# A change to a kernel

A Trainium2 kernel in raw Bass. Each change is traced through the code before it is run; then its result is given, and at the end why.

## The inputs

From the reference program:

~~~python
kernel_name = 'mk_gnn_resnorm_d4_gnn_r32_eda0b3'
~~~

The reference program's inputs, by name, type and shape:

~~~text
x: float32 [3125, 64]
src: int32 [100000]
dst: int32 [100000]
edge_attr_16: float32 [100000, 16]
edge_attr_64: float32 [100000, 64]
edge_attr_9: float32 [100000, 9]
edge_type_64: int32 [100000]
edge_weight1: float32 [100000, 1]
L0_gnn_W_l: float32 [64, 64]
L0_gnn_b_l: float32 [64]
L0_gnn_W_r: float32 [64, 64]
L0_gnn_b_r: float32 [64]
L0_gnn_W_e: float32 [16, 64]
L0_gnn_att: float32 [4, 16]
L0_gnn_bias: float32 [64]
L0_gnn_gamma: float32 [64]
L0_gnn_beta: float32 [64]
L1_gnn_Wq: float32 [64, 128]
L1_gnn_Cqk: float32 [64, 9, 128]
L1_gnn_Cv: float32 [64, 9, 128]
L1_gnn_k_w1: float32 [64, 64]
L1_gnn_k_b1: float32 [64]
L1_gnn_k_w2: float32 [64, 128]
L1_gnn_k_b2: float32 [128]
L1_gnn_v_w1: float32 [64, 64]
L1_gnn_v_b1: float32 [64]
L1_gnn_v_w2: float32 [64, 128]
L1_gnn_v_b2: float32 [128]
L1_gnn_W_out: float32 [128, 64]
L1_gnn_W_self: float32 [64, 64]
L1_gnn_gamma: float32 [64]
L1_gnn_beta: float32 [64]
L2_gnn_Wq: float32 [64, 64]
L2_gnn_bq: float32 [64]
L2_gnn_Wk: float32 [64, 64]
L2_gnn_bk: float32 [64]
L2_gnn_Wv: float32 [64, 64]
L2_gnn_bv: float32 [64]
L2_gnn_Wo: float32 [64, 64]
L2_gnn_bo: float32 [64]
L2_gnn_Wf: float32 [64, 64]
L2_gnn_bf: float32 [64]
L2_gnn_gamma: float32 [64]
L2_gnn_beta: float32 [64]
L3_gnn_basis: float32 [64, 64, 64]
L3_gnn_comp: float32 [64, 64]
L3_gnn_bias: float32 [64]
L3_gnn_res_w: float32 [64, 64]
L3_gnn_res_b: float32 [64]
L3_gnn_gamma: float32 [64]
L3_gnn_beta: float32 [64]
~~~

## The kernel

This version passes the check below. Parts that the changes do not touch are left out, as marked.

~~~python
import concourse.bass as bass
from concourse import mybir
from contextlib import ExitStack
F32 = mybir.dt.float32
I32 = mybir.dt.int32
BF16 = mybir.dt.bfloat16
F32R = mybir.dt.float32r
ALU = mybir.AluOpType
ACT = mybir.ActivationFunctionType
AX = mybir.AxisListType
NODES, EDGES, D = 3125, 100000, 64
P = 128
# ... lines 13 to 16 left out
J = 784
NCH = J // C
EPAD = P * J
RELS = 64
SH = 9
# ... lines 22 to 27 left out
assert NP * K == NODES and NCH % 2 == 0 and EPAD >= EDGES
# ... lines 29 to 39 left out
def graph_kernel(nc, x, dst_shifted, src, ea16, ea64t, ea9, etype, ew, w64, we, cfix, w2, b1, b2, wout, vecs, basis,
# ... lines 41 to 60 left out
    with top:
# ... lines 62 to 88 left out
        def phase_semaphore(name):
            sem = nc.alloc_semaphore(unique(name))
# ... lines 91 to 105 left out
            def wait(self, back=0):
                self.eng.wait_ge(self.sem, self.base + (self.n - back))
# ... lines 108 to 110 left out
        def chunks(eng, step, peeled=2):
            for t in range(peeled):
                step(t, t // 2, t % 2, t == 0, False)
            with eng.Fori(peeled // 2, NCH // 2 - 1) as n:
                step(n * 2, n, 0, False, False)
                step(n * 2 + 1, n, 1, False, False)
            step(NCH - 2, NCH // 2 - 1, 0, False, False)
            step(NCH - 1, NCH // 2 - 1, 1, False, True)
        def wait(eng, sem, value):
            if not isinstance(value, int) or value > 0:
                eng.wait_ge(sem, value)
                if eng is nc.sync and not isinstance(value, int):
                    eng.sem_inc(parked, 1)
# ... lines 124 to 133 left out
        with ExitStack() as ctx:
# ... lines 135 to 156 left out
            with nc.Block() as block:
# ... lines 158 to 213 left out
                def _(v):
# ... lines 215 to 223 left out
                    for half in range(2):
                        ks = slice(13 * half, 13 * half + 13)
# ... lines 226 to 485 left out
        def before(n, b):
            return n - (1 - b)
        class Edges:
# ... lines 489 to 579 left out
            def gathers(self, pool):
                def step(t, n, b, first, last):
# ... lines 582 to 585 left out
                    for c in range(C):
                        for g, (tab, _, which) in enumerate(self.tables):
                            pool.indirect_dma_start(
                                out=self.G[g][b][:, c, :], out_offset=None, in_=tab,
                                in_offset=bass.IndirectOffsetOnAxis(ap=self.IDX[which][b][:, c:c + 1], axis=0),
# ... lines 591 to 692 left out
            def drain_stores(self, act):
                for b in range(2):
                    wait(act, self.stored[b], NCH // 2 * 16)
        def edges_0(src_ap):
            with ExitStack() as ctx:
# ... lines 698 to 703 left out
                WKV = e.pair("WKV", [P, C, 256])
# ... lines 705 to 720 left out
                with nc.Block() as block:
                    @block.sync
                    def _(sp):
# ... lines 724 to 738 left out
                        def store_weights(t, n, b):
                            wait(sp, wkv_out, t * 4 + 4)
                            sp.dma_start(row_view(wkv_tab, t), WKV[b][:, :, :]).then_inc(wkv_stored[b], 16)
# ... lines 742 to 755 left out
                        for b in range(2):
                            store_weights(NCH - 2 + b, NCH // 2 - 1, b)
                        for b in range(2):
                            wait(sp, wkv_stored[b], NCH // 2 * 16)
                        wait(sp, spread_q_zeroed, NCH * 16)
# ... lines 761 to 812 left out
                    def _(act):
# ... lines 814 to 828 left out
                        def take_weights(t, n, b, early):
                            if not early:
                                wait(act, wkv_stored[b], n * 16)
                            for cc in range(4):
                                wait(act, wkv_done, t * 4 + (cc + 1))
                                nc.scalar.activation(WKV[b][:, 2 * cc:2 * cc + 2, :].rearrange("p c n -> p (c n)"),
# ... lines 835 to 969 left out
        def edges_1(src_ap):
            with ExitStack() as ctx:
                e = Edges(ctx, 1, [(x1_tab, 64, "src")], {"src": src_ap})
                S9, WKV = e.pair("S9", [P, C, SH + 1]), e.pair("WKV", [P, C, 256])
# ... lines 974 to 982 left out
                RW = e.pair("RW", [P, C, 256])
# ... lines 984 to 986 left out
                COLS = [e.bank(f"COLS{i}") for i in range(4)]
                xs_ready, staged, evacuated, split = (e.sem("xs_ready"), e.sem("staged"), e.sem("evacuated"),
                                                      e.sem("split"))
                col_done, col_used = e.sem("col_done"), e.sem("col_used")
# ... lines 991 to 997 left out
                with nc.Block() as block:
                    @block.sync
                    def _(sp):
# ... lines 1001 to 1005 left out
                        def step(t, n, b, first, last):
# ... lines 1007 to 1009 left out
                            if not first:
                                wait(sp, col_used, t * 4 - 4)
                            sp.dma_start(WKV[b][:, :, :], row_view(wkv_tab, t)).then_inc(wkv_in[b], 16)
# ... lines 1013 to 1018 left out
                    def _(pool):
# ... lines 1020 to 1024 left out
                        def ask(t, n, b):
                            wait(pool, wkv_in[b], (n + 1) * 16)
                            wait(pool, q_expanded, t + 1)
                            nc.gpsimd.tensor_tensor(WKV[b][:, :, 0:128], WKV[b][:, :, 0:128], Q[b][:, :, :], ALU.mult)\
                              .then_inc(asked, 1)
                        def messages(t, n, b):
                            wait(pool, e.exps_ready, t + 1)
                            wait(pool, col_used, t * 4 + 4)
                            wait(pool, e.scanned, t)
                            nc.gpsimd.tensor_tensor(
                                e.MSG[:, 0:128, 1:1 + C].rearrange("p (h c) j -> p h c j", c=CH),
                                RW[b][:, :, 128:256].rearrange("p j (h c) -> p h c j", c=CH),
                                e.EX[b][:, 1, :, :].unsqueeze(2).to_broadcast([P, 8, CH, C]), ALU.mult)\
                              .then_inc(weighted, 1)
                        def step(t, n, b, first, last):
# ... lines 1040 to 1055 left out
                            if not first:
                                ask(t - 1, before(n, b), 1 - b)
                        chunks(pool, step, 4)
                        messages(NCH - 4, NCH // 2 - 2, 0)
                        ask(NCH - 1, NCH // 2 - 1, 1)
                        for t in range(NCH - 3, NCH):
                            messages(t, t // 2, t % 2)
                    @block.tensor
                    def _(pe):
# ... lines 1065 to 1082 left out
                        def column(t, b, h, c, first):
                            which = 2 * h + c // 2
                            if c == 0:
                                wait(pe, evacuated, t * 10 + (5 * h + WHOLE))
                            if c % 2 == 0 and not first:
                                wait(pe, col_used, t * 4 + (which - 3))
                            edges_ = slice(c * P, (c + 1) * P)
                            acc = COLS[which][:, (c % 2) * 256:(c % 2 + 1) * 256]
# ... lines 1091 to 1093 left out
                                wait(pe, split, (t * 2 + (h + 1)) * (5 - WHOLE))
                            for k in range(5 - WHOLE):
                                hi = XHI[h][:, k, edges_]
                                nc.tensor.matmul(acc, hi, CHI[:, k, :], start=(WHOLE + k == 0), stop=False)
                                last = nc.tensor.matmul(acc, hi, CLO[:, k, :], start=False, stop=(k == 4 - WHOLE))
                                if k < 4 - WHOLE:
                                    nc.tensor.matmul(acc, XLO[h][:, k, edges_], CHI[:, k, :], start=False,
                                                     stop=False)
                            if c % 2 == 1:
                                last.then_inc(col_done, 1)
                        def half_step(t, b, h, first, column_before):
                            wait(pe, xs_ready, t * 2 + (h + 1))
                            turn(t, b, h, 0, first)
                            turn(t, b, h, 1, first)
                            column_before(0)
                            turn(t, b, h, 2, first)
                            turn(t, b, h, 3, first)
                            column_before(1)
                            turn(t, b, h, 4, first)
                            column_before(2)
                            column_before(3)
                        def step(t, n, b, first, last):
                            if first:
                                half_step(0, 0, 0, True, lambda c: None)
                            else:
                                half_step(t, b, 0, False,
                                          lambda c: column(t - 1, 1 - b, 1, c, isinstance(t, int) and t == 1))
                            half_step(t, b, 1, first, lambda c: column(t, b, 0, c, first))
                        chunks(pe, step)
                        for c in range(4):
                            column(NCH - 1, 1, 1, c, False)
                    @block.scalar
                    def _(act):
                        wait(act, e.ready, e.N_READY)
                        def evacuate(t, b, h, first):
                            if not first:
                                wait(act, col_done, t * 4 - (2 if h == 0 else 0))
                            for k in range(5):
                                wait(act, staged, t * 10 + (5 * h + k + 1))
                                nc.scalar.activation(XF[h][:, k, :] if k < WHOLE else XHI[h][:, k - WHOLE, :],
                                                     RING[ring(h, k, b)][:, :], ACT.Copy).then_inc(evacuated, 1)
                        def step(t, n, b, first, last):
                            evacuate(t, b, 0, first)
                            evacuate(t, b, 1, first)
                            if not isinstance(t, int) or t >= 2:
                                e.store_rows(act, t - 2, n - 1, b, isinstance(t, int) and t < 4)
                            if not first:
                                e.factors(act, t - 1, before(n, b), 1 - b, isinstance(t, int) and t == 1)
                        chunks(act, step, 4)
                        e.store_rows(act, NCH - 2, NCH // 2 - 1, 0, False)
                        e.factors(act, NCH - 1, NCH // 2 - 1, 1, False)
                        e.store_rows(act, NCH - 1, NCH // 2 - 1, 1, False)
                        e.drain_stores(act)
                    @block.vector
                    def _(v):
                        wait(v, e.ready, e.N_READY)
                        wait(v, w_in, 16 * 3)
                        nc.vector.tensor_copy(CHI[:, :, :], CF[:, WHOLE:5, :]).then_inc(rounded, 1)
                        wait(v, rounded, 1)
                        nc.vector.tensor_tensor(CLO[:, :, :], CF[:, WHOLE:5, :], CHI[:, :, :].bitcast(F32),
                                                ALU.subtract).then_inc(c_split, 1)
                        def outer(t, n, b, first, half):
                            if half == 0:
                                wait(v, e.rows_in[0][b], (n + 1) * (16 * C))
                                wait(v, e.attr_in[b], (n + 1) * 16)
                            if not first:
                                wait(v, staged, t * 10 - (5 if half == 0 else 0))
                            j = slice(4 * half, 4 * half + 4)
                            nc.vector.tensor_tensor(
                                XS[:, j, :, :],
                                e.G[0][b][:, j, :].unsqueeze(2).to_broadcast([P, 4, SH + 1, 64]),
                                S9[b][:, j, :].unsqueeze(3).to_broadcast([P, 4, SH + 1, 64]), ALU.mult)\
                              .then_inc(xs_ready, 1)
                        def lows(t, b, h, first):
                            if not first:
                                wait(v, col_done, t * 4 - (2 if h == 0 else 0))
                            for k in range(WHOLE, 5):
                                rows = slice(0, P) if k < 4 else slice(64, P)
                                hi = XHI[h][rows, k - WHOLE, :]
                                wait(v, evacuated, t * 10 + (5 * h + k + 1))
# ... lines 1174 to 1188 stand in the diff
                                wait(v, first_q_in, 16)
                            wait(v, q_in[b], (n + 1) * 16)
                            wait(v, here, t * 2 + 2)
                            row = FIRST_Q[:, :] if first else Q[1 - b][:, C - 1, :]
                            for j in range(C):
                                ins = nc.vector.scalar_tensor_tensor(out=Q[b][:, j, :], in0=row,
                                                                     scalar=SAME_HERE[b][:, j:j + 1],
                                                                     in1=Q[b][:, j, :], op0=ALU.mult, op1=ALU.add)
                                row = Q[b][:, j, :]
                                if j < C - 1:
                                    st.then(ins)
                            ins.then_inc(q_expanded, 1)
                        def logits(t, n, b, first):
                            st = Steps(v, e.a_steps, t * 6)
                            wait(v, col_used, (t + 1) * 4)
                            if not first:
                                wait(v, e.args_ready, t)
                            e.breaks(st, t)
                            st.do(nc.vector.tensor_reduce(e.LG[:, :, 1:1 + C].rearrange("p h j -> p j h"),
                                                          RW[b][:, :, 0:128].rearrange("p j (h c) -> p j h c", c=CH),
                                                          AX.X, ALU.add))
                            e.maxima(v, st, t, n, b, first)
                            assert st.n == 6, st.n
                        def sums(t, n, b, first):
                            st = Steps(v, e.b_steps, t * 2)
                            wait(v, e.decays_ready, t * 2 + 2)
                            wait(v, e.scanned, t)
                            st.do(nc.vector.tensor_copy(e.MSG[:, 128:136, 1:1 + C], e.EX[b][:, 1, :, :]))
                            st.do(nc.vector.tensor_copy(e.MSG[:, :, 0:1], SC[1 - b][:, :, C:C + 1]))
                            wait(v, weighted, t + 1)
                            st.wait()
                            if not first:
                                wait(v, e.copied_out, (t - 1) * 2)
                            flat = lambda ap: ap.rearrange("p r j -> p (r j)")
                            nc.vector.tensor_tensor_scan(flat(SC[b][:, :, :]), flat(e.DEC[b][:, :, :]),
                                                         flat(e.MSG[:, :, :]), 0.0, ALU.mult, ALU.add)\
                                .then_inc(e.scanned, 1)
                            wait(v, e.scanned, t + 1)
                        def step(t, n, b, first, last):
                            if first:
# ... lines 1229 to 1251 stand in the diff
            H, R, WD = HEADS[layer], SUMS[layer], ROW[layer]
            FE = H * CH
            has_weights = R > FE
            groups = H // 4
            GR = 64 + 4 * has_weights
            with ExitStack() as ctx:
                def s(name):
                    return phase_semaphore(name)
                def bank(name):
                    return ctx.enter_context(nc.psum_tensor(unique(name), [P, 512], F32))
                GN = sb("GN", [P, K, WD], F32, ctx)
                GC = sb("GC", [P, K, WD], F32, ctx)
                MX = sb("MX", [P, K, H], F32, ctx)
                Y = sb("Y", [P, K, 64], F32, ctx)
                SQ = sb("SQ", [P, K, 64], F32, ctx)
                AT = sb("AT", [P, K * P], F32, ctx)
                LROW = sb("LROW", [P, 3, GR], F32, ctx)
                CT = sb("CT", [P, 3, P], F32, ctx)
                CW = sb("CW", [P, 5, P], F32, ctx)
                CS = sb("CS", [P, 2, 1 + P], F32, ctx)
                CROW = sb("CROW", [P, WD], F32, ctx)
                SM = sb("SM", [P, 8, 64], F32, ctx)
                SN = sb("SN", [P, 6, K], F32, ctx)
                TP = [bank("TP0"), bank("TP1")]
                CP, CB, PB = bank("CP"), bank("CB"), bank("PB")
                PO = [bank("PO0"), bank("PO1")]
                dve, carried = s("dve"), s("carried")
                rows_in, carry_in, stored = s("rows_in"), s("carry_in"), s("stored")
                c_rows, c_tp, c_arg, c_exp, c_sum, c_back, c_row = (s("c_rows"), s("c_tp"), s("c_arg"), s("c_exp"),
                                                                    s("c_sum"), s("c_back"), s("c_row"))
                merge_arg, merge_exp, agg_ready, agg_t, agg_c, agg_mm, agg_add = (
                    s("merge_arg"), s("merge_exp"), s("agg_ready"), s("agg_t"), s("agg_c"), s("agg_mm"), s("agg_add"))
                bn_part, bn_sum, bn_var, bn_sd = s("bn_part"), s("bn_sum"), s("bn_var"), s("bn_sd")
                ln_var, ln_sd, gelu_in, gelu_out, done = s("ln_var"), s("ln_sd"), s("gelu_in"), s("gelu_out"), s("done")
                tab = carry_tabs[layer]
                project_agg = layer in (1, 2)
                units = GROUPS
                N = slice(0, NP)
                with nc.Block() as block:
                    @block.gpsimd
                    def _(pool):
                        for k in range(K):
                            pool.indirect_dma_start(
                                out=GN[N, k, :], out_offset=None, in_=scan_tabs[layer],
                                in_offset=bass.IndirectOffsetOnAxis(ap=END_AT[N, k:k + 1], axis=0),
                            ).then_inc(rows_in, 16)
                            if k == 12:
                                pool.wait_ge(carries_nulled, 16 * 4)
                                pool.wait_ge(c_row, groups)
                                pool.indirect_dma_start(
                                    out=tab, in_=CROW[:, :], in_offset=None,
                                    out_offset=bass.IndirectOffsetOnAxis(ap=CARRY_AT[:, 0:1], axis=0),
                                    bounds_check=NPAD - 1, oob_is_err=False).then_inc(carried, 16)
                    @block.sync
                    def _(sp):
                        sp.wait_ge(carried, 16)
                        sp.dma_start(GC[:, :, :], tab.rearrange("(p k) f -> p k f", k=K)).then_inc(carry_in, 16)
                        if layer == 3:
                            sp.wait_ge(done, 1)
                            sp.dma_start(out.rearrange("(p k) f -> p k f", k=K), X[N, :, :]).then_inc(stored, 16)
                            sp.wait_ge(stored, 16)
                    @block.tensor
                    def _(pe):
                        for g in range(groups):
                            pe.wait_ge(c_rows, g + 1)
                            for n in range(3):
                                last = nc.tensor.transpose(CP[0:GR, n * P:(n + 1) * P], LROW[:, n, :], IDENT[:, :])
                            last.then_inc(c_tp, 1)
                            pe.wait_ge(c_sum, g + 1)
                            nc.tensor.transpose(CB[:, 0:GR], CS[0:GR, 0, 0:P], IDENT[0:GR, 0:GR]).then_inc(c_back, 1)
                            nc.tensor.transpose(CB[:, P:P + GR], CS[0:GR, 1, 0:P], IDENT[0:GR, 0:GR])\
                              .then_inc(c_back, 1)
                        if project_agg:
                            weights = WO_T[:, :] if layer == 1 else wcol("Wo")
                            pe.wait_ge(agg_ready, 1)
                            for u, (k0, m) in enumerate(units):
                                if u >= 2:
                                    pe.wait_ge(agg_c, u - 1)
                                for c in range(m):
                                    last = nc.tensor.transpose(TP[u % 2][0:FE, c * P:c * P + NP],
# ... lines 1332 to 1527 left out
def kernel(**inputs):
# ... lines 1529 to 1539 left out
    arrays = {
# ... lines 1541 to 1544 left out
        "ea64t": padded(a["edge_attr_64"], EPAD).reshape(P, NCH, C // 2, 2, 64).transpose(1, 3, 4, 2, 0)
                 .reshape(NCH, P, 4 * P),
# ... lines 1547 to 1571 left out
~~~

## The check

Each version is built for the chip and then run in the instruction-level simulator with its race detector on. The run must end, and the outputs must be finite and agree with the reference within bounds. A version can fail by a data race, a semaphore race, a deadlock, NaN or inf, wrong values, a read of memory that it has not written, or a refusal by the build. The simulator fills memory that was never written with NaN and refuses most reads of bytes that still belong to an earlier tile.

## Change 1, to the kernel above

~~~diff
--- before.py
+++ after.py
@@ -1174,15 +1174,14 @@
                                 nc.vector.tensor_tensor(XLO[h][:, k - WHOLE, :] if k < 4 else hi,
                                                         RING[ring(h, k, b)][rows, :], hi.bitcast(F32),
                                                         ALU.subtract).then_inc(split, 1)
-                        def products(t, n, b, half):
-                            if half == 0:
+                        def product(t, n, b, which):
+                            if which == 0:
                                 wait(v, asked, t + 1)
-                            for which in (2 * half, 2 * half + 1):
-                                two = slice(2 * which, 2 * which + 2)
-                                wait(v, col_done, t * 4 + (which + 1))
-                                nc.vector.tensor_tensor(RW[b][:, two, :],
-                                                        COLS[which][:, :].rearrange("p (c n) -> p c n", c=2),
-                                                        WKV[b][:, two, :], ALU.mult).then_inc(col_used, 1)
+                            two = slice(2 * which, 2 * which + 2)
+                            wait(v, col_done, t * 4 + (which + 1))
+                            nc.vector.tensor_tensor(RW[b][:, two, :],
+                                                    COLS[which][:, :].rearrange("p (c n) -> p c n", c=2),
+                                                    WKV[b][:, two, :], ALU.mult).then_inc(col_used, 1)
                         def expand_q(t, n, b, first):
                             st = Steps(v, q_steps, t * (C - 1))
                             if first:
@@ -1229,23 +1228,28 @@
                                 for half in range(2):
                                     outer(0, 0, 0, True, half)
                                 expand_q(0, 0, 0, True)
+                            lows(t, b, 0, first)
+                            if not first:
+                                product(t - 1, before(n, b), 1 - b, 2)
                             if not last:
                                 outer(t + 1, n + b, 1 - b, False, 0)
-                            lows(t, b, 0, first)
-                            if not first:
-                                products(t - 1, before(n, b), 1 - b, 1)
+                            if not first:
+                                product(t - 1, before(n, b), 1 - b, 3)
                                 logits(t - 1, before(n, b), 1 - b, isinstance(t, int) and t == 1)
+                            if not last:
+                                expand_q(t + 1, n + b, 1 - b, False)
+                            lows(t, b, 1, first)
+                            product(t, n, b, 0)
+                            if not last:
+                                outer(t + 1, n + b, 1 - b, False, 1)
+                            product(t, n, b, 1)
                             if not isinstance(t, int) or t >= 2:
                                 sums(t - 2, n - 1, b, isinstance(t, int) and t == 2)
-                            if not last:
-                                expand_q(t + 1, n + b, 1 - b, False)
-                                outer(t + 1, n + b, 1 - b, False, 1)
-                            lows(t, b, 1, first)
-                            products(t, n, b, 0)
                         chunks(v, step, 4)
                         end = NCH - 1
                         sums(end - 1, NCH // 2 - 1, 0, False)
-                        products(end, NCH // 2 - 1, 1, 1)
+                        product(end, NCH // 2 - 1, 1, 2)
+                        product(end, NCH // 2 - 1, 1, 3)
                         logits(end, NCH // 2 - 1, 1, False)
                         sums(end, NCH // 2 - 1, 1, False)
         def finish_layer(layer):
~~~

### Trace

1. The diff, hunk by hunk.
   - Hunk 1: `products(t, n, b, half)` becomes `product(t, n, b, which)`, one quarter per call. It touches `COLS[which]`, `WKV[b]`, `RW[b]`, `asked`, `col_done` and `col_used`. The `asked` wait stays only at `which == 0`.
   - Hunk 2, loop body: `outer(t+1, half 0)` moves after `lows(t,0)` and `product(t-1,2)`. `expand_q(t+1)` now stands directly before `lows(t,1)`. `outer(t+1, half 1)` moves between `product(t,0)` and `product(t,1)`. `sums(t-2)` moves from before `expand_q` to the end of the step. These touch `XS`, `Q`, `RW`, `MSG`, `SC`, `xs_ready`, `q_expanded`, `scanned` and `weighted`.
   - Hunk 2, tail: `products(end, ..., 1)` becomes `product` 2 and then 3.

2. Do the split products keep the counts? Chunk 0 gives `product` 0 and 1 in step 0, then 2 and 3 in step 1, so `col_used` reaches 1, 2, 3, 4. For t=5, `which` 0 to 3 wait `col_done` 21, 22, 23, 24. The last chunk gets 0 and 1 in the loop and 2 and 3 in the tail. The order is 0, 1, 2, 3 for every chunk, and quarters 1 to 3 follow the `asked` wait of quarter 0 on the same queue. Operands and shapes are unchanged, with one PSUM input each. Nothing is lost here.

3. Can the moved `outer(t+1, half 0)` starve the TensorEngine? Take t=5. `lows(5,0)` waits `evacuated` up to 55, which needs turns 0 to 4 of half 0. Those need `xs_ready` 11, given by `outer(5, half 0)` in step 4. `product(4,2)` waits `col_done` 19, from `column(4,...,h=1,c=1)`, issued after turn 3 of the same half step. That column's `col_used` wait is 4*4+(2-3)=15, which is `product(3,2)`, already done. `outer(6, half 0)` waits `staged` 60-5=55, already implied by `lows`. `product(4,3)` waits `col_done` 20, from columns c=2 and 3, which sit in `half_step(5,...,0)` and need no `XS` of chunk 6. No cycle forms.

4. Can the moved `outer(t+1, half 1)` starve it? At t=5, `product(5,0)` waits `col_done` 21, from columns c=0 and 1 inside `half_step(5,...,1)`. That half step starts on `xs_ready` 12, given by `outer(5, half 1)` in vector step 4. Column 0 waits `col_used` 5*4-3=17, which is `product(4,0)`. Then `outer(6, half 1)` waits `staged` 60, already needed by `lows(5,1)`. `product(5,1)` waits `col_done` 22, whose columns need `split` from `lows(5,0)` and `col_used` 18, both done. This closes on the order of `column_before` calls.

5. Does the later `sums(t-2)` block ScalarE? `store_rows(act, t-2)` follows `evacuate(t,1)` on that queue. `lows(t,1)` needs only `evacuate(t,1)`, and `product(t,1)` needs only TensorEngine columns. So the vector queue can reach `sums(t-2)` while ScalarE is held. Its `decays_ready` count of 2(t-2)+2 belongs to factors(t-2), issued in ScalarE step t-1. The body of `store_rows` is left out, but the queue order shows no loop.

6. What did the old place of `sums(t-2)` hold back? It contains `wait(v, weighted, t + 1)`; called with t-2 this is `weighted` ≥ t-1, the completion of `messages(t-2)` on GpSimd. That instruction reads `RW[b][:, :, 128:256]`, all eight j rows. `RW = e.pair("RW", ...)` has two buffers, so chunk t writes the buffer that `messages(t-2)` reads. Formerly the vector queue passed `weighted` t-1 before `products(t, n, b, 0)` wrote `RW[b]`. Now `product(t,0)` writes columns 0:256 of j rows 0:2, and `product(t,1)` writes rows 2:4, both before that wait.

7. Is there another edge from `messages(t-2)` to `product(t,0)`? Its own waits are `asked` t+1 and `col_done` 4t+1. The first comes from `ask(t)` on GpSimd, so that queue's order matters. The printed tail decides it for the last chunk: `messages(NCH - 4, ...)`, then `ask(NCH - 1, ...)`, then messages for NCH-3, NCH-2 and NCH-1. With J=784 and the eight-row buffers, NCH is 98 if C is 8. Then `ask(97)` comes before `messages(95)`. Thus `asked` 98 releases `product(97,0)` while `messages(95)` has not even been issued. Both use `RW[1]`.

8. Could the remaining waits on the vector path cover this? The latest `weighted` wait before `product(97,0)` is now in `sums(94)`, at the end of vector step 96, and it asks for 95, meaning `messages(94)`. `messages(95)` raises 96. `lows(97,1)` waits `evacuated`, whose ScalarE queue has passed `store_rows` for chunk 94, not anything after `messages(95)`. `logits(96)` waits `args_ready` 96, tied to factors of chunk 95. That is a producer for `messages(95)`, not a consumer. `expand_q` is not called in the last step. `col_done` 389 comes from TensorEngine columns, whose printed waits are on `evacuated`, `split` and `col_used`. Lines inside `maxima` and `breaks` are not printed, so any wait there cannot be judged; no printed line supplies the edge.

9. Does `messages` protect itself instead? `messages(95)` waits `exps_ready` 96, `col_used` 384 and `scanned` 95. The `col_used` count says chunk 95's products are finished. It is a lower bound and does not stop `product(97,0)` from raising the count to 389 and overwriting `RW[1]`. `scanned` 95 is `sums(94)`, just before vector step 97. So the GpSimd read of `RW[1]` and the vector write of rows 0:4 both become possible in step 97, with nothing between them. Separate engines run independently, and the shared SBUF port lock described in the Trainium skill's SBUF page gives exclusion in some cases, not the required order.

10. Is it only the last chunk? The steady-state lines are left out, but the tail implies messages lag four steps. If so, `product(2,0)` already meets the read of `messages(0)` in `RW[0]`. The vector queue reaches it before `sums(0)`, which is now at the end of step 2. The printed tail alone is enough for the finding.

11. Does moving `expand_q(t+1)` before `sums(t-2)` add a hazard? It writes `Q[b]` behind `q_in` and `here`, and reads `Q[1 - b]`; `sums` uses neither. The producer of `here` is left out, and the move removes a prior wait rather than adding one. No fault is shown.

12. Weighing: no deadlock shows in the vector, TensorEngine and ScalarE orders, and the counts agree. The lost order is the WAR one on `RW[b]`, where VectorE products of chunk t race the GpSimd read by `messages(t-2)`. Wrong values could also follow from the overwritten rows, but the unordered accesses come first and the race detector should report them on any schedule. The forecast is a data race on `RW`.

Verdict before the run: it fails with a data race (chance of passing: 5 in 100).

### Result

The version failed with a data race.

~~~text
RaceCondition: Single-core race (core 0)
WRITE(RW0) without proper synchronization with prior op READ(RW0) which is Pool instruction #975, but this WRITE is only synchronized with Pool instructions through #968.
Prior Instruction I-2543 :  PL TensorTensor wait:S[scanned_2]>=R[Pool_tmp_2535] out=[dt.float32@MSG_2_set+1:[[1224, 128], [9, 128], [1, 8]]] in=[dt.float32@RW0_set+128:[[2048, 128], [1, 128], [256, 8]], dt.float32@EX0_2_set+64:[[128, 128], [8, 8], [0, 16], [1, 8]]] op=AluOpType.mult  update:S[weighted]++1
Current Instruction I-4118 : DVE TensorTensor wait:S[col_done]>=9 out=[dt.float32@RW0_set:[[2048, 128], [1, 512]]] in=[dt.float32@COLS0_set:[[512, 128], [1, 512]], dt.float32@WKV0_2_set:[[2048, 128], [1, 512]]] op=AluOpType.mult  update:S[col_used]++1
~~~

## Trying a fix

Step 10 found this: `col_done` ≥ 9 is `product(2,0)`, 4*2+1, writing RW0 that Pool #975 still reads; vector is ordered only after #968. `product` must wait for `weighted` ≥ t-1 before quarter 0; quarter 1 follows on that queue, so the late `sums` can stay.

~~~diff
--- before.py
+++ after.py
@@ -1178,4 +1178,5 @@
                             if which == 0:
                                 wait(v, asked, t + 1)
+                                wait(v, weighted, t - 1)
                             two = slice(2 * which, 2 * which + 2)
                             wait(v, col_done, t * 4 + (which + 1))
~~~

`weighted` ≥ t-1 counts `messages(t-2)`, the last reader of `RW[b]`, and `wait` skips it for t = 0 and 1. That message needs `scanned` t-2, given by `sums(t-3)` one vector step earlier, so no printed cycle forms. The new risk is a deadlock, or a second race, through the earlier `expand_q` or left-out Pool lines. Before the change the same count was awaited ahead of both, which favours a pass. Chance of passing: 86 in 100.

The patched version passed the check.

The run confirms that the added wait orders `product(2,0)` behind `messages(0)`; the patched version was not run on a chip. It cures the fault: both early quarters wait for the read of all eight j rows. It gives up their overlap with `messages(t-2)`, and that of `outer(t + 1, n + b, 1 - b, False, 1)`, which stands between them on the queue; every move of the change stays. "Ahead of both" is wrong for Pool lines, which run on another queue: the old wait preceded `expand_q`. In the `sums(t-2)` of a step the `weighted` wait now repeats a count already awaited; the two `sums` calls of the tail still need theirs.

## Why change 1 failed

The deciding rule is in the code: `RW` has two buffers, and across engines only `weighted` guards their reuse. Before the change, `sums(t-2)` held the vector queue at that count ahead of `products(t, n, b, 0)`. The Trainium skill's overview says engines synchronize only through semaphores, so a chip could feed chunk 2's products into chunk 0's messages. Not run on a chip.

The trace in hindsight. Steps 6, 7 and 9 decided it: the lost `weighted` wait, the tail order of `ask` before `messages`, and the absence of another edge. The trace argued the pair at `product(97,0)`, with C taken as 8 and `maxima` and `breaks` not printed; the message reports the early pair of step 10.

Step 3 is inexact in "That column's `col_used` wait": the wait stands under `if c % 2 == 0`, so it belongs to the column with c=0, which precedes c=1 on the same queue. The count 15 and the finding of no cycle stand.

Step 5 is false in "`lows(t,1)` needs only `evacuate(t,1)`": `lows` also has `wait(v, col_done, t * 4 - (2 if h == 0 else 0))`, which is `t * 4` for h=1. `product(t-1,3)` already waited for that value, so no cycle follows.

Steps 5, 8, 10 and 11 rested partly on left-out lines: `store_rows`, `maxima` and `breaks`, the GpSimd steady state, and the producer of `here`. The first result confirms step 10's pair, and for chunk 2 it confirms step 8's finding that no other edge orders it. The patched version keeps both the late `sums` of step 5 and the `expand_q` move of step 11, and passes in the simulator.

To carry over. When a block containing a semaphore wait is moved later on a queue, list the reads and writes it now follows and find, for each that conflicts with another engine's access, another edge, direct or through other waits, that orders it behind the completion of that access. Here the conflict was a write against the other engine's last read of the buffer. With two buffers, check chunk t against the reader of chunk t-2.
